# Start-up order of the fused cross-attention and MoE kernel: first loads, mask bias of batch 0, weight products, and first-use waits across all engines

A Trainium2 kernel in raw Bass, reviewed for correctness before it was run.

## The reference

~~~python
import numpy as np
import jax
import jax.numpy as jnp
def _softmax(x, axis=-1):
    return jax.nn.softmax(x, axis=axis)
def _gelu(x):
    return jax.nn.gelu(x, approximate=True)
def _silu(x):
    return jax.nn.silu(x)
def _sigmoid(x):
    return jax.nn.sigmoid(x)
def _layernorm(x, axis=-1, eps=1e-05):
    m = jnp.mean(x, axis=axis, keepdims=True)
    v = jnp.var(x, axis=axis, keepdims=True)
    return (x - m) / jnp.sqrt(v + eps)
def _scatter_add(tgt, idx, src, axis=0):
    return tgt.at[idx].add(src)
def _segment_sum(src, seg, n):
    return jax.ops.segment_sum(src, seg, n)
kernel_name = 'mk_xattn_ffn_d1_seqx_r8_6a6c9f'
def setup_inputs(seed: int=0):
    np.random.seed(seed)
    _w = jnp.asarray
    def _rec_inputs():
        import jax
        import jax.numpy as jnp
        _rk = jax.random.key(seed)
        x = -0.0003929 + 0.9999 * jax.random.normal(jax.random.fold_in(_rk, 1), (16, 256, 128), jnp.float32)
        _lenS = 256 - jax.random.randint(jax.random.fold_in(_rk, 7), (16,), 0, max(1, 256 // 4) + 1, jnp.int32)
        _lenS2 = 1601 - jax.random.randint(jax.random.fold_in(_rk, 8), (16,), 0, max(1, 1601 // 4) + 1, jnp.int32)
        _ctx_1024P = jax.random.normal(jax.random.fold_in(_rk, 11), (16, 16, 128), jnp.float32)
        _ctx_1024c = jax.random.dirichlet(jax.random.fold_in(_rk, 511), 0.3 * jnp.ones((16,), jnp.float32), (16, 1601))
        _ctx_1024t = jnp.einsum('bsk,bkd->bsd', _ctx_1024c, _ctx_1024P)
        _ctx_1024t = _ctx_1024t * jax.lax.rsqrt(jnp.mean(jnp.square(_ctx_1024t)) + 1e-12) * 0.953939
        ctx_1024 = 2.81802e-05 + 1.00001 * (_ctx_1024t + 0.3 * jax.random.normal(jax.random.fold_in(_rk, 611), (16, 1601, 128), jnp.float32))
        _validS = jnp.arange(256)[None, :] < _lenS[:, None]
        _validS2 = jnp.arange(1601)[None, :] < _lenS2[:, None]
        _causal = jnp.tril(jnp.ones((256, 256), dtype=bool))
        mask_BxS2_ik0 = jnp.where(jnp.broadcast_to(_validS2[:, :], (16, 1601)), 0, 1).astype(jnp.int32)
        return (x, ctx_1024, mask_BxS2_ik0)
    x, ctx_1024, mask_BxS2_ik0 = _rec_inputs()
    def _L0_xattn_setup():
        import jax, jax.numpy as jnp
        import numpy as np
        D = 128
        NEG = -1000000000.0
        key = jax.random.key(seed)
        ks = jax.random.split(key, 9)
        B, Lq, Lk, d = (8, 256, 256, D)
        s = 1.0 / np.sqrt(d)
        return {'hm_tokens': jax.random.normal(ks[0], (B, Lq, d), jnp.float32), 'text_tokens': jax.random.normal(ks[1], (B, Lk, d), jnp.float32), 'text_mask': jax.random.randint(ks[2], (B, Lk), 0, 2, jnp.int32), 'Wq': jax.random.normal(ks[3], (d, d), jnp.float32) * s, 'bq': jnp.zeros((d,), jnp.float32), 'Wk': jax.random.normal(ks[4], (d, d), jnp.float32) * s, 'bk': jnp.zeros((d,), jnp.float32), 'Wv': jax.random.normal(ks[5], (d, d), jnp.float32) * s, 'bv': jnp.zeros((d,), jnp.float32)}
    _L0_xattn_all = _L0_xattn_setup()
    _L0_xattn_in = {k: v for k, v in _L0_xattn_all.items() if k in ('Wq', 'bq', 'Wk', 'bk', 'Wv', 'bv')}
    del _L0_xattn_all
    def _L0_ffn_setup():
        import jax, jax.numpy as jnp
        import numpy as np
        DIM = 128
        HIDDEN = 256
        N_EXPERTS = 8
        TOP_K = 2
        EPS = 1e-06
        def rms_norm(x, scale, eps=EPS):
            ms = jnp.mean(jnp.square(x.astype(jnp.float32)), axis=-1, keepdims=True)
            s = scale.astype(jnp.float32) * jax.lax.rsqrt(ms + eps)
            return x * s.astype(x.dtype)
        def moe_linear(xf, ids, W):
            E = W.shape[0]
            out = jnp.zeros((xf.shape[0], W.shape[1]), dtype=xf.dtype)
            for e in range(E):
                out = out + jnp.where((ids == e)[:, None], xf @ W[e].T, 0.0)
            return out
        key = jax.random.key(seed)
        k1, k2, k3, k4 = jax.random.split(key, 4)
        x = jax.random.normal(k1, (4, 512, DIM), dtype=jnp.float32)
        norm_scale = jnp.ones((DIM,), dtype=jnp.float32)
        w_router = jax.random.normal(k2, (N_EXPERTS, DIM), dtype=jnp.float32) / np.sqrt(DIM)
        lim_up = np.sqrt(6.0 / (DIM + 2 * HIDDEN))
        w_up = jax.random.uniform(k3, (N_EXPERTS, 2 * HIDDEN, DIM), dtype=jnp.float32, minval=-lim_up, maxval=lim_up)
        lim_dn = np.sqrt(6.0 / (HIDDEN + DIM))
        w_down = jax.random.uniform(k4, (N_EXPERTS, DIM, HIDDEN), dtype=jnp.float32, minval=-lim_dn, maxval=lim_dn)
        return {'x': x, 'norm_scale': norm_scale, 'w_router': w_router, 'w_up': w_up, 'w_down': w_down}
    _L0_ffn_all = _L0_ffn_setup()
    _L0_ffn_in = {k: v for k, v in _L0_ffn_all.items() if k in ('norm_scale', 'w_router', 'w_up', 'w_down')}
    del _L0_ffn_all
    return {'x': x, 'ctx_1024': ctx_1024, 'mask_BxS2_ik0': mask_BxS2_ik0, 'L0_xattn_Wq': _L0_xattn_in['Wq'], 'L0_xattn_bq': _L0_xattn_in['bq'], 'L0_xattn_Wk': _L0_xattn_in['Wk'], 'L0_xattn_bk': _L0_xattn_in['bk'], 'L0_xattn_Wv': _L0_xattn_in['Wv'], 'L0_xattn_bv': _L0_xattn_in['bv'], 'L0_ffn_norm_scale': _L0_ffn_in['norm_scale'], 'L0_ffn_w_router': _L0_ffn_in['w_router'], 'L0_ffn_w_up': _L0_ffn_in['w_up'], 'L0_ffn_w_down': _L0_ffn_in['w_down']}
def reference(x, ctx_1024, mask_BxS2_ik0, L0_xattn_Wq, L0_xattn_bq, L0_xattn_Wk, L0_xattn_bk, L0_xattn_Wv, L0_xattn_bv, L0_ffn_norm_scale, L0_ffn_w_router, L0_ffn_w_up, L0_ffn_w_down):
    import jax
    import jax.numpy as jnp
    def _L0_xattn_ref(hm_tokens, text_tokens, text_mask, Wq, bq, Wk, bk, Wv, bv):
        import jax, jax.numpy as jnp
        import numpy as np
        D = 128
        NEG = -1000000000.0
        d = hm_tokens.shape[-1]
        Q = hm_tokens @ Wq + bq
        K = text_tokens @ Wk + bk
        V = text_tokens @ Wv + bv
        scores = jnp.einsum('bqd,bkd->bqk', Q, K) / jnp.sqrt(jnp.float32(d))
        scores = jnp.where(text_mask[:, None, :] == 0, jnp.float32(NEG), scores)
        attn = jax.nn.softmax(scores, axis=-1)
        return jnp.einsum('bqk,bkd->bqd', attn, V)
    def _L0_ffn_ref(x, norm_scale, w_router, w_up, w_down):
        import jax, jax.numpy as jnp
        import numpy as np
        DIM = 128
        HIDDEN = 256
        N_EXPERTS = 8
        TOP_K = 2
        EPS = 1e-06
        def rms_norm(x, scale, eps=EPS):
            ms = jnp.mean(jnp.square(x.astype(jnp.float32)), axis=-1, keepdims=True)
            s = scale.astype(jnp.float32) * jax.lax.rsqrt(ms + eps)
            return x * s.astype(x.dtype)
        def moe_linear(xf, ids, W):
            E = W.shape[0]
            out = jnp.zeros((xf.shape[0], W.shape[1]), dtype=xf.dtype)
            for e in range(E):
                out = out + jnp.where((ids == e)[:, None], xf @ W[e].T, 0.0)
            return out
        B, S, D = x.shape
        skip = x
        xn = rms_norm(x, norm_scale)
        scores = (xn @ w_router.T).astype(jnp.float32)
        scores_topk, idx = jax.lax.top_k(scores, TOP_K)
        weights = jax.nn.softmax(scores_topk, axis=-1)
        xf = jnp.broadcast_to(xn[..., None, :], (B, S, TOP_K, D)).reshape(-1, D)
        ids = idx.reshape(-1)
        up = moe_linear(xf, ids, w_up)
        u, gate = jnp.split(up, 2, axis=-1)
        h = u * jax.nn.silu(gate)
        down = moe_linear(h, ids, w_down)
        down = down.reshape(B, S, TOP_K, D)
        out = jnp.sum(down * weights[..., None].astype(down.dtype), axis=-2)
        return out + skip
    x = x + _L0_xattn_ref(_layernorm(x, axis=-1), ctx_1024, mask_BxS2_ik0, L0_xattn_Wq, L0_xattn_bq, L0_xattn_Wk, L0_xattn_bk, L0_xattn_Wv, L0_xattn_bv)
    x = x + _L0_ffn_ref(_layernorm(x, axis=-1), L0_ffn_norm_scale, L0_ffn_w_router, L0_ffn_w_up, L0_ffn_w_down)
    return x
_drawn_inputs = setup_inputs
def setup_inputs(seed=0):
    import zlib
    import numpy as np
    out = dict(_drawn_inputs(seed))
    spreads = {'L0_xattn_bq': (0.0, 0.357),
     'L0_xattn_bk': (0.0, 0.8),
     'L0_xattn_bv': (0.0, 0.1),
     'L0_ffn_norm_scale': (1.0, 0.2)}
    factors = {}
    for name, (base, spread) in spreads.items():
        noise = np.random.default_rng([zlib.crc32(name.encode()), seed]).standard_normal(out[name].shape)
        drawn = base * np.exp(spread * noise) if base else spread * noise
        out[name] = jnp.asarray(drawn.astype(out[name].dtype))
    for name, factor in factors.items():
        out[name] = (out[name] * factor).astype(out[name].dtype)
    return out
~~~

## The kernel before

This version passed the check below.

Parts that the change does not touch are left out, as marked.

~~~python
from contextlib import ExitStack
import concourse.bass as bass
from concourse import mybir
F32 = mybir.dt.float32
F32R = mybir.dt.float32r
I32 = mybir.dt.int32
U32 = mybir.dt.uint32
ALU = mybir.AluOpType
ACT = mybir.ActivationFunctionType
AX = mybir.AxisListType
P = 128
LN_EPS = 1e-5
RMS_EPS = 1e-6
MASKED = -(2.0 ** 100)
PADDED = -(2.0 ** 120)
LOWEST = -3.4e38
BANK = 512
def wait(eng, sem, value):
    if not isinstance(value, int) or value > 0:
        eng.wait_ge(sem, value)
def xattn_moe(nc, x, ctx_rows, ctx_cols, mask, wq_t, wk_t, wv, bq, bk, bv, norm_scale, w_router_t,
              w_up_t, w_down_t, out):
    B, SQ, D = x.shape
    SK = ctx_rows.shape[1]
    E, _, H2 = w_up_t.shape
    H = H2 // 2
    QT = SQ // P
    UNITS = B * QT
    SCORE_CHUNKS = 4
    CW = -(-SK // SCORE_CHUNKS)
    CW += CW % 2
    SKE = SCORE_CHUNKS * CW
    TOK = B * SQ
    KT = -(-SK // P)
    TAIL = SK - (KT - 1) * P
    GROUPS = -(-KT // 4)
    HC = H // P
    SCALE = float(D) ** -0.5
    assert D == P and QT == 2 and B % 2 == 0 and B >= 6 and GROUPS == 4 and CW <= BANK and TAIL < P and HC == 2 and E == 8
    PAIRS = B // 2
    RING = 4
    TOP_K = 2
    FIRST_UNITS = UNITS * 3 // 4
    PHASES = 2
    NB = TOP_K * UNITS + E - 1
    FULL = TOP_K * FIRST_UNITS - E + 1
    COVERED = FULL + 2 * (E - 1) + 1
    SEGMENTS = 3 * E
    REGION = (UNITS + 1) * P
    ROWS = E * REGION + (E - 1) * P
    W = D + 2
    KEPT = 8
    FILLS = 2 * E - 1
    XR = 12
    YR = 6
    ROOM = 24
    CH = 4
    LATE_SLOTS = [0, 2, 5, 8]
    LAST_RANK = 11
    FILL_LOAD = FULL - E - 4
    PART_LOAD = COVERED + 8
    SUM_STEP = COVERED + 10
    SUMMED_EARLY = 2
    STORED_EARLY = SUMMED_EARLY // 2
# ... lines 65 to 69 left out
    rows_in = nc.dram_tensor("rows_in", [ROWS, W], F32, kind="Internal").ap()
    parts = nc.dram_tensor("parts", [TOP_K * TOK + FILLS * P, D], F32, kind="Internal").ap()
    part_tiles = parts[0:TOP_K * TOK].rearrange("(p u c) d -> p u c d", p=P, c=TOP_K)
    mbias_dram = nc.dram_tensor("mbias_dram", [B, SK], F32, kind="Internal").ap()
    st = ExitStack()
    with st:
        def sb(name, shape, dt=F32):
            return st.enter_context(nc.sbuf_tensor(name, shape, dt))
        def sem(name):
            return st.enter_context(nc.semaphore(name))
# ... lines 80 to 177 left out
        ends_f = sb("ends_f", [P, PHASES, E])
        row_end = sb("row_end", [P, E], I32)
        owner = sb("owner", [P, NB], I32)
        start_row = sb("start_row", [P, NB], I32)
        blk_x = sb("blk_x", [P, XR, W])
        xt_high = sb("xt_high", [P, 2, P], F32R)
        xt_low = sb("xt_low", [P, 2, P], F32R)
        inner = mbias[:].rearrange("p a n -> p (a n)")[:, YR * D:YR * D + 4 * 2 * H].rearrange("p (s j h) -> p s j h", s=4, j=2)
        th, sg, hid, hid_t = inner[:, 0], inner[:, 1], inner[:, 2], inner[:, 3]
        blk_y = mbias[:].rearrange("p a n -> p (a n)")[:, 0:YR * D].rearrange("p (j d) -> p j d", j=YR)
        got = attention[:, 0:ROOM * TOP_K * D].rearrange("p (u c d) -> p u c d", u=ROOM, c=TOP_K)
        ps = st.enter_context(nc.psum_tensor("ps", [P, 8, BANK], F32))
        ps_scores = ps[:, 0:SCORE_CHUNKS, 0:CW]
        ps_turn = ps[:, 4:6, :]
        ps_o = ps[:, 6, :]
        ps_misc = ps[:, 7, :]
        RANK = 384
        s_consts_qk = sem("query_key_consts_loaded")
        s_consts = sem("other_consts_loaded")
        s_wdn = sem("down_weights_loaded")
        s_wup = sem("up_weights_loaded")
        s_wup_high = sem("up_weights_high")
        s_wup_low = sem("up_weights_low")
        s_mbias = [sem(f"mbias_loaded{j}") for j in range(2)]
        s_x = [sem(f"x_loaded{j}") for j in range(2)]
        s_ctx = [sem(f"ctx_loaded{j}") for j in range(2)]
        s_ctxt = sem("ctxt_loaded")
        s_ctxt_high = sem("ctxt_high")
        s_ctxt_low = sem("ctxt_low")
        s_mask = sem("mask_loaded")
        s_mrows = sem("mask_bias_made")
        s_mstore = sem("mask_bias_stored")
        s_stored = sem("stored")
        s_blk = [sem(f"block_rows_loaded{j}") for j in range(XR)]
        s_sent = [sem(f"block_result_scattered{j}") for j in range(XR)]
        s_scat = [sem(f"rows_scattered{j}") for j in range(KEPT)]
        s_fill = sem("row_ends_filled")
        s_got = [sem(f"parts_loaded{n}") for n in range(UNITS // CH)]
        s_pool = sem("pool_consts_set")
        s_ident = sem("ident_ready")
        s_xb = sem("x_plus_bv_ready")
# ... lines 219 to 229 left out
        s_xt = sem("xt_ready")
        s_wqk = sem("query_key_product_ready")
        s_gt = sem("gt_ready")
        s_rt = sem("rt_ready")
# ... lines 234 to 242 left out
        s_xtc = sem("xt_copied")
        s_wqkc = sem("query_key_product_copied")
        s_rtc = sem("rt_copied")
        s_e2 = sem("e2_ready")
# ... lines 247 to 249 left out
        s_th = sem("tanh_ready")
        s_iota = sem("iota_ready")
        s_moment_consts = sem("moment_consts_set")
        s_wr = sem("router_weights_scaled")
# ... lines 254 to 294 left out
        def is_unit(u):
            return not isinstance(u, int) or 0 <= u < UNITS
        def is_block(m):
            return not isinstance(m, int) or 0 <= m < NB
        def run(eng, slot, before_steps, step):
            for u in range(UNITS - 1):
# ... lines 301 to 307 left out
        def sent(eng, m):
            if m >= 0:
                eng.wait_ge(s_sent[m % XR], 16 * (m // XR + 1))
        @block.sync
        def _(sp):
            def load_x(b):
                wait(sp, s_xn1, b - 1)
                wait(sp, s_xb, b - 1)
                sp.dma_start(x_in[:, b % 2], x_tiles[b]).then_inc(s_x[b % 2], 16)
            def load(i, j):
                b = 2 * i + j
                wait(sp, s_ctxt_low, b)
                sp.dma_start(ctxt_in[:], ctx_cols[b]).then_inc(s_ctxt, 16)
                if isinstance(i, int) and b == 0:
                    sp.wait_ge(s_mstore, 16)
                wait(sp, s_max, QT * (b - 1))
                sp.dma_start(mbias[:, j, 0:SK], mbias_dram[b].partition_broadcast(P)).then_inc(s_mbias[j], 16)
                if b + 1 < B:
                    load_x(b + 1)
                wait(sp, s_pv, QT * (b - 1))
                sp.dma_start(ctx_sb[:, j, 0:KT - 1],
                             ctx_rows[b][0:(KT - 1) * P].rearrange("(t p) d -> p t d", p=P)).then_inc(s_ctx[j], 16)
                sp.dma_start(ctx_sb[0:TAIL, j, KT - 1], ctx_rows[b][(KT - 1) * P:SK]).then_inc(s_ctx[j], 16)
            def load_expert(e):
                wait(sp, s_wup_low, e)
                sp.dma_start(wup_in[:].unsqueeze(1), w_up_t[bass.ds(e, 1)].rearrange("e d h -> d e h")).then_inc(s_wup, 16)
                sp.dma_start(wdn_sb[:, bass.ds(e, 1)],
                             w_down_t[bass.ds(e, 1)].rearrange("e (c p) d -> p e c d", p=P)).then_inc(s_wdn, 16)
            sp.dma_start(mask_i, mask).then_inc(s_mask, 16)
            for dst, src in ((wqt_sb[:], wq_t), (wkt_sb[:], wk_t), (bq_col[:], bq), (bk_col[:], bk)):
                sp.dma_start(dst, src).then_inc(s_consts_qk, 16)
            load_x(0)
            load(0, 0)
            for dst, src in ((wv_sb[:], wv), (wr_in[:], w_router_t), (bv_rows[:], bv.partition_broadcast(P)),
                             (norm_col[:], norm_scale)):
                sp.dma_start(dst, src).then_inc(s_consts, 16)
            load(0, 1)
            load_expert(0)
            for b in range(2, B):
                load(b // 2, b % 2)
                if b % 2 == 1:
                    load_expert(b // 2)
            end_regs = [sp.alloc_register(f"row_end{e}") for e in range(E)]
            start_regs = [sp.alloc_register(f"start_row{k}") for k in range(CH)]
            def fill_rest():
                sp.wait_ge(s_filler, 2)
                sp.dma_start(rows_in[E * REGION:ROWS].rearrange("(n p) w -> p n w", p=P), filler[:, E:FILLS]).then_inc(s_fill, 16)
            def fill_end(e):
                if e == 0:
                    sp.wait_ge(s_owner, 2)
                    sp.load(end_regs, row_end[0:1])
                row = sp.snap(end_regs[e], min_val=0, max_val=E * REGION - P)
                sp.dma_start(rows_in[bass.ds(row, P)], filler[:, e]).then_inc(s_fill, 16)
# ... lines 361 to 363 left out
            def load_block(m):
# ... lines 365 to 371 left out
                if k == 0 or m == FULL:
                    n = min(CH - k, (FULL if m < FULL else NB) - m)
                    sp.load(start_regs[k:k + n], start_row[0:1, m:m + n])
                sent(sp, m - XR)
                row = sp.snap(start_regs[k], min_val=0, max_val=ROWS - P)
# ... lines 377 to 407 left out
        N_CONSTS = 4 * 16
        @block.gpsimd
        def _(pool):
            def make_xb(i, j):
# ... lines 412 to 417 left out
                last.then_inc(s_xb, 1)
            def rstd_of_x(i, j):
                pool.wait_ge(s_ve1, 2 * i + j + 1)
                wait(pool, s_xn1, 2 * i + j)
                pool.tensor_tensor(rstd1[:], ve1[:], minus_half[:], ALU.pow).then_inc(s_rs1, 1)
            def coefficients(i, k):
                u = 4 * i + k
                if is_unit(u - 1):
# ... lines 426 to 431 left out
                    pool.wait_ge(s_mm, u)
                    pool.tensor_tensor(shift2[:, j], rstd2[:, j], minus_mean[:].broadcast_to([P, 2]), ALU.mult)
                    pool.tensor_tensor(scale2[:, j], rstd2[:, j, 0:1], ones[:, 0:1], ALU.add).then_inc(s_coef, 1)
            def count_batch(b):
# ... lines 436 to 444 left out
            def name_results(b):
                r = 2 * b % KEPT
                pool.wait_ge(s_xn2, 2 * b + 2)
                pool.iota(kept[:, r:r + 2, :, D].bitcast(I32), pattern=[[TOP_K, 2], [1, TOP_K]], base=2 * b * TOP_K,
                          channel_multiplier=TOP_K * UNITS).then_inc(s_ids, 1)
            def scatter(n):
# ... lines 451 to 458 left out
            for part in (ctxt_high, ctxt_low):
                pool.memset(part[:, :, SK:SKE].bitcast(F32), 0.0).then_inc(s_pad, 1)
            pool.memset(mbias[:, :, SK:SKE], PADDED).then_inc(s_pad, 1)
            pool.memset(ident[:], 0.0).then_inc(s_pool, 1)
            pool.memset(xn1[:, :, :, D:D + 1], 1.0).then_inc(s_ones1, 1)
            pool.memset(minus_half[:], -0.5).then_inc(s_pool, 1)
            pool.memset(ve_mul[:, 0:1], 1.0).then_inc(s_moment_consts, 1)
            pool.memset(ve_mul[:, 1:2], 1.0 + RMS_EPS).then_inc(s_moment_consts, 1)
            pool.memset(ve_add[:, 0:1], LN_EPS).then_inc(s_moment_consts, 1)
            pool.memset(ve_add[:, 1:2], RMS_EPS * LN_EPS).then_inc(s_moment_consts, 1)
            pool.iota(iota_i[:], pattern=[[1, E]], base=0, channel_multiplier=0).then_inc(s_pool, 1)
            pool.wait_ge(s_pool, 3)
            pool.affine_select(out=ident[:], in_=ident[:], compare_op=ALU.not_equal, fill=1.0, base=0,
                               pattern=[[-1, P]], channel_multiplier=1).then_inc(s_ident, 1)
            pool.tensor_copy(iota_f[:], iota_i[:]).then_inc(s_iota, 1)
            rstd_of_x(0, 0)
            rstd_of_x(0, 1)
            pool.memset(filler[:], 0.0).then_inc(s_filler, 1)
            pool.memset(ones[:], 1.0).then_inc(s_tables, 1)
            pool.iota(count_i[:], pattern=[[1, NB]], base=0, channel_multiplier=0).then_inc(s_tables, 1)
            pool.iota(region_i[:], pattern=[[REGION // P, E]], base=0, channel_multiplier=0).then_inc(s_tables, 1)
            pool.iota(limit_i[:], pattern=[[REGION, E], [P, UNITS]], base=0, channel_multiplier=0).then_inc(s_tables, 1)
            pool.iota(regions_i[:, 0:SEGMENTS], pattern=[[0, 3], [REGION, E]], base=0,
                      channel_multiplier=0).then_inc(s_tables, 1)
            pool.iota(regions_i[:, SEGMENTS:SEGMENTS + 1], pattern=[[0, 1]], base=E * REGION,
                      channel_multiplier=0).then_inc(s_tables, 1)
            pool.memset(starts[:], 0.0).then_inc(s_tables, 1)
            pool.memset(begins[:], 0.0).then_inc(s_tables, 1)
            pool.wait_ge(s_filler, 1)
            pool.iota(filler[:, :, D].bitcast(I32), pattern=[[P, FILLS]], base=TOP_K * TOK,
                      channel_multiplier=1).then_inc(s_filler, 1)
            pool.wait_ge(s_tables, 8)
            pool.affine_select(out=before[:], in_=ones[:], compare_op=ALU.is_gt, fill=0.0, base=0,
                               pattern=[[1, P]], channel_multiplier=-1).then_inc(s_tables, 1)
            pool.tensor_copy(count_f[:], count_i[:]).then_inc(s_tables, 1)
            pool.tensor_copy(ones_r[:], ones[:]).then_inc(s_tables, 1)
            pool.tensor_copy(seen[:, 0], region_i[:]).then_inc(s_tables, 1)
            pool.tensor_copy(limit[:], limit_i[:]).then_inc(s_tables, 1)
            pool.tensor_copy(regions[:], regions_i[:]).then_inc(s_tables, 1)
            pool.wait_ge(s_tables, 14)
            pool.tensor_copy(before_r[:], before[:]).then_inc(s_tables, 1)
            pool.wait_ge(s_consts, N_CONSTS)
            make_xb(0, 0)
            def slot(u):
                b = u // 2
                coefficients(u // 4, u % 4)
                if u % 2 == 0:
                    if b >= 3:
                        scatter(4 * (b - 3))
                    if b >= 2:
                        count_batch(b - 2)
                        name_results(b - 2)
                    if b >= 3 and u != 2 * B + 2:
                        scatter(4 * (b - 3) + 1)
                else:
                    if b + 2 < B:
                        rstd_of_x((b + 2) // 2, b % 2)
                    if b + 1 < B:
                        make_xb((b + 1) // 2, (b + 1) % 2)
# ... lines 518 to 520 left out
            def send_result(m):
                pool.wait_ge(s_y2, m + 1)
                pool.indirect_dma_start(parts, bass.IndirectOffsetOnAxis(ap=blk_x[:, m % XR, D:D + 1].bitcast(I32), axis=0),
                                        blk_y[:, m % YR], None).then_inc(s_sent[m % XR], 16)
            for u in range(UNITS - 1):
# ... lines 526 to 534 left out
                        scatter(TOP_K * (UNITS - 4) + 1 + n)
                if m == LAST_RANK:
                    for n in range(2 * TOP_K):
                        scatter(TOP_K * (UNITS - 2) + n)
                send_result(m)
        @block.scalar
        def _(act):
            act.wait_ge(s_pool, 3)
            act.activation(warm[:], minus_half[:, 0:1], ACT.Exp)
            act.wait_ge(s_mrows, 1)
            act.dma_start(mbias_dram, mbias_rows).then_inc(s_mstore, 16)
            act.wait_ge(s_consts_qk, N_CONSTS)
            def prep_xt(i, j):
                b = 2 * i + j
                act.wait_ge(s_xt, b + 1)
                wait(act, s_gt, b)
                act.activation(xt_sb[:], ps_misc[:, 0:SQ], ACT.Copy).then_inc(s_xtc, 1)
            def norm_unit(u):
                act.wait_ge(s_coef, u + 1)
                if u >= KEPT:
                    act.wait_ge(s_scat[u % KEPT], 16 * TOP_K * (u // KEPT))
                act.activation(kept[:, u % KEPT, :, 0:D], x1[:, u % RING:u % RING + 1].broadcast_to([P, TOP_K, D]),
                               ACT.Identity, bias=shift2[:, u % 2, 1:2], scale=rstd2[:, u % 2, 1:2]).then_inc(s_xn2, 1)
            def add_skip(u):
                act.activation(base_all[:, u], x1[:, u % RING], ACT.Identity, bias=shift2[:, u % 2, 0:1],
                               scale=scale2[:, u % 2]).then_inc(s_base, 1)
            def exp_unit(i, k):
                u = 4 * i + k
                act.wait_ge(s_ebias, u + 1)
                wait(act, s_turned, GROUPS * (u - 1))
                wait(act, s_rsum, u - 3)
                act.activation(probs[:, k % 2], scores[:, 0:SK], ACT.Exp, bias=ebias[:, k:k + 1], scale=SCALE,
                               accum_out=esum[:, k:k + 1]).then_inc(s_exp, 1)
            def copy_turned_row(u):
                act.wait_ge(s_rt, u + 1)
                wait(act, s_logits, u - 1)
                act.activation(xnt[:, u % 2], ps_misc[:, 0:P], ACT.Copy).then_inc(s_rtc, 1)
            def copy_probs_t(u, g):
                act.wait_ge(s_turned, GROUPS * u + g + 1)
                if g == 0:
                    wait(act, s_pv, u)
                act.activation(probs_t[:, g * BANK:(g + 1) * BANK], ps_turn[:, g % 2], ACT.Copy).then_inc(s_pt_act, 1)
            def copy_o(u):
                act.wait_ge(s_pv, u + 1)
# ... lines 579 to 584 left out
            def even_slot(i, k):
                u = 4 * i + k
                if is_unit(u + 2):
                    prep_xt(*((i, 1) if k == 0 else (i + 1, 0)))
                if is_unit(u):
                    copy_probs_t(u, 0)
# ... lines 591 to 596 left out
                if is_unit(u - 2):
                    add_skip(u - 2)
                if k == 2 and is_unit(u):
                    split_up_weights(i)
                if is_unit(u + 1):
# ... lines 602 to 606 left out
            def odd_slot(i, k):
# ... lines 608 to 618 left out
                if is_unit(u + 3):
                    split_ctxt(i + 1, k // 2)
                if is_unit(u + 1):
                    exp_unit(*((i, k + 1) if k < 3 else (i + 1, 0)))
# ... lines 623 to 626 left out
            def slot(i, k):
                (even_slot, odd_slot)[k % 2](i, k)
            def split_ctxt(i, j):
                b = 2 * i + j
                act.wait_ge(s_ctxt, 16 * (b + 1))
                wait(act, s_scores, QT * (b - 1))
                act.activation(ctxt_high[:, j, 0:SK], ctxt_in[:], ACT.Copy).then_inc(s_ctxt_high, 1)
            def split_up_weights(e):
                act.wait_ge(s_wup, 16 * (e + 1))
                if e == 0:
                    act.wait_ge(s_consts, N_CONSTS)
                act.activation(wup_high[:, bass.ds(e, 1)], wup_in[:].unsqueeze(1), ACT.Copy,
                               scale=norm_col[:]).then_inc(s_wup_high, 1)
            prep_xt(0, 0)
            split_ctxt(0, 0)
            exp_unit(0, 0)
            split_ctxt(0, 1)
            def block_xt(m):
                act.wait_ge(s_bxt, m + 1)
                wait(act, s_up, m - 1)
                act.activation(xt_high[:, m % 2], ps[:, 0, 0:P], ACT.Copy).then_inc(s_xt_high, 1)
            def step(m):
                if is_block(m + 1):
                    block_xt(m + 1)
                if is_block(m):
# ... lines 652 to 666 left out
        def _(dve):
# ... lines 668 to 691 left out
            def gt_first(i, j):
                b = 2 * i + j
                dve.wait_ge(s_gt, b + 1)
                wait(dve, s_scores, QT * (b - 1))
                dve.tensor_scalar(gt_high[:, j], ps_misc[:, 0:SQ], side_sb[:, 0:1], None, ALU.add).then_inc(s_gth, 1)
            def gt_second(i, j):
                b = 2 * i + j
# ... lines 699 to 710 left out
            def maximum(i, k):
                u = 4 * i + k
                j = k // 2
                dve.wait_ge(s_scores, u + 1)
                dve.wait_ge(s_mbias[j], 16 * (i + 1))
                wait(dve, s_exp, u)
                take_waits(1)
# ... lines 718 to 721 left out
            def bias_sum(i, k):
# ... lines 723 to 726 left out
                dve.tensor_scalar(smax2[:, k:k + 1], smax[:, k:k + 1], qbk[:, j, k % 2:k % 2 + 1], -SCALE, ALU.add,
                                  ALU.mult).then_inc(s_max2, 1)
            def bias(i, k):
                u = 4 * i + k
                dve.wait_ge(s_max2, u + 1)
                dve.scalar_tensor_tensor(ebias[:, k:k + 1], qbk[:, k // 2, k % 2:k % 2 + 1], SCALE, smax2[:, k:k + 1],
                                         ALU.mult, ALU.add).then_inc(s_ebias, 1)
            def post_sum(i, kk):
                u = 4 * i + kk
# ... lines 736 to 755 left out
            def ln2_var(i, kk):
# ... lines 757 to 759 left out
                if u == 0:
                    dve.wait_ge(s_moment_consts, 4)
                dve.scalar_tensor_tensor(ve2[:], ve_mul[:], mv2[:, 1:2], ve_add[:], ALU.mult, ALU.add).then_inc(s_ve2, 1)
                wait(dve, s_coef, u)
                dve.tensor_scalar(minus_mean[:], mv2[:, 0:1], -1.0, None, ALU.mult).then_inc(s_mm, 1)
            def best(i, kk):
                dve.wait_ge(s_logits, 4 * i + kk + 1)
                take_waits(3)
                dve.max(top[:], ps_misc[:, 0:E]).then_inc(s_top, 1)
            def best_index(i, kk):
                dve.wait_ge(s_top, 4 * i + kk + 1)
                take_waits(4)
                dve.max_index(top_i[:], top[:], ps_misc[:, 0:E]).then_inc(s_lg, 1)
            def best_difference(i, kk):
                wait(dve, s_e2, 4 * i + kk)
# ... lines 775 to 783 left out
            def gates_hot(i, kk):
                u = 4 * i + kk
                dve.wait_ge(s_topf, u + 1)
                dve.tensor_tensor(hot[:, :, u], iota_f[:].unsqueeze(1).broadcast_to([P, TOP_K, E]),
                                  top_f[:, kk % 2].unsqueeze(2).broadcast_to([P, TOP_K, E]), ALU.is_equal).then_inc(s_hot, 1)
            def gates_first(i, kk):
                dve.wait_ge(s_den, 4 * i + kk + 1)
                dve.wait_ge(s_xn2, 4 * i + kk + 1)
                dve.reciprocal(unit_gates(i, kk)[:, 0:1], den[:]).then_inc(s_w1, 1)
            def gates_second(i, kk):
                dve.wait_ge(s_w1, 4 * i + kk + 1)
                w = unit_gates(i, kk)
                dve.tensor_tensor(w[:, 1:2], w[:, 0:1], e2[:, kk % 2], ALU.mult).then_inc(s_gates, 1)
            def split_ctxt(i, j):
                b = 2 * i + j
                dve.wait_ge(s_ctxt_high, b + 1)
# ... lines 800 to 802 left out
            def split_up_weights(e):
                dve.wait_ge(s_wup_high, e + 1)
                dve.scalar_tensor_tensor(wup_low[:, bass.ds(e, 1)], wup_in[:].unsqueeze(1), norm_col[:],
                                         wup_high[:, bass.ds(e, 1)].bitcast(F32), ALU.mult, ALU.subtract).then_inc(s_wup_low, 1)
            def last_probs_t(i, k):
                u = 4 * i + k
                dve.wait_ge(s_turned, GROUPS * (u + 1))
                wait(dve, s_pv, u)
                dve.tensor_copy(probs_t[0:TAIL, (KT - 1) * P:KT * P],
                                ps_turn[0:TAIL, (GROUPS - 1) % 2, 0:P]).then_inc(s_pt_dve, 1)
            def even_slot(i, k):
                u = 4 * i + k
# ... lines 815 to 859 left out
            def odd_slot(i, k):
# ... lines 861 to 895 left out
                if is_unit(u - 2):
                    best_difference(i, k - 2)
                    best_number(i, k - 2)
                if k == 3 and is_unit(u + 1):
                    split_up_weights(i)
                if is_unit(u + 3):
                    ln1_norm(i + 1, k // 2)
                if u >= 5:
                    find_places((u - 5) // 2)
                if u == FIRST_UNITS + 5:
                    table_rows(0, FULL, E)
            def slot(i, k):
                (even_slot, odd_slot)[k % 2](i, k)
            dve.wait_ge(s_mask, 16)
            dve.tensor_scalar(mbias_rows, mask_i, 0, MASKED, ALU.is_equal, ALU.mult).then_inc(s_mrows, 1)
            dve.wait_ge(s_iota, 1)
            def ln1(i, j):
                ln1_stats(i, j)
                ln1_moments(i, j)
                ln1_var(i, j)
                ln1_norm(i, j)
            dve.wait_ge(s_wqk, 1)
            dve.tensor_copy(wqk_sb[:], ps_misc[:, 0:D])
            dve.tensor_copy(wqbk_rows[:], ps_misc[:, D:2 * D + 1])
            dve.tensor_copy(side_sb[:], ps_misc[:, 2 * D + 1:2 * D + 2]).then_inc(s_wqkc, 1)
            ln1(0, 0)
            dve.wait_ge(s_pad, 3)
            gt_first(0, 0)
            gt_second(0, 0)
            dve.wait_ge(s_ones1, 1)
            query_bias(0, 0)
            split_ctxt(0, 0)
            maximum(0, 0)
            bias_sum(0, 0)
            bias(0, 0)
            ln1(0, 1)
            dve.wait_ge(s_consts, N_CONSTS)
            dve.tensor_scalar(wr_sb[:], wr_in[:], norm_col[:], None, ALU.mult).then_inc(s_wr, 1)
            planned = [0]
            def then(instruction):
                planned[0] += 1
                instruction.then_inc(s_plan, 1)
                dve.wait_ge(s_plan, planned[0])
            def find_places(b):
                us = slice(2 * b, 2 * b + 2)
                dve.wait_ge(s_rank, b + 1)
                if 2 * b + 2 in (FIRST_UNITS, UNITS):
                    g = 0 if 2 * b + 2 == FIRST_UNITS else 1
                    then(dve.tensor_copy(ends_f[:, g], ps_misc[:, RANK + 2 * E:RANK + 3 * E]))
                spots = ps_misc[:, RANK:RANK + 2 * E].rearrange("p (u e) -> p u e", u=2)
                dve.tensor_tensor(spot_k[:], hot[:, :, us], spots.unsqueeze(1).broadcast_to([P, TOP_K, 2, E]),
                                  ALU.mult).then_inc(s_spot, 1)
                dve.wait_ge(s_spot, b + 1)
                dve.tensor_reduce(place_f[:], spot_k[:], AX.X, ALU.add).then_inc(s_summed, 1)
                dve.wait_ge(s_summed, b + 1)
                dve.tensor_copy(place[:, :, us], place_f[:]).then_inc(s_place, 1)
            def reach(n, ends, units, first, compare):
                shape = [P, E, units]
                then(dve.tensor_tensor(filled[:, :, 0:units], ends.unsqueeze(2).broadcast_to(shape),
                                       limit[:, :, first:first + units], compare))
                return dve.tensor_reduce(reached[:, n], filled[:, :, 0:units], AX.X, ALU.add)
            def order_segments(n):
                then(dve.tensor_tensor_scan(begins[:, 1:n + 1], ones[:, 0:n], segments[:, 0:n], 0.0, ALU.mult, ALU.add))
                then(dve.tensor_tensor(offsets[:, 0:n + 1], starts[:, 0:n + 1], begins[:, 0:n + 1], ALU.subtract))
                then(dve.scalar_tensor_tensor(offsets[:, 0:n + 1], offsets[:, 0:n + 1], float(P), regions[:, 0:n + 1], ALU.mult,
                                              ALU.add))
                then(dve.tensor_tensor(jump[:, 0:n], offsets[:, 1:n + 1], offsets[:, 0:n], ALU.subtract))
# ... lines 963 to 1012 left out
            def step(m):
                if is_block(m + 1):
                    split_block(m + 1)
                if is_block(m):
                    dve.wait_ge(s_th, m + 1)
                    dve.scalar_tensor_tensor(sg[:, m % 2], th[:, m % 2], 1.0, ps[:, 2 + m % 2, H:H2], ALU.add,
                                             ALU.mult).then_inc(s_sg, 1)
                    dve.wait_ge(s_sg, m + 1)
                    wait(dve, s_ht, m - 1)
                    dve.scalar_tensor_tensor(hid[:, m % 2], sg[:, m % 2], 0.5, ps[:, 2 + m % 2, 0:H], ALU.mult,
                                             ALU.mult).then_inc(s_h, 1)
                if m == LAST_RANK + 1:
                    find_places(B - 1)
# ... lines 1026 to 1038 left out
        def _(pe):
            pe.wait_ge(s_consts_qk, N_CONSTS)
            pe.wait_ge(s_pad, 3)
            pe.wait_ge(s_ident, 1)
            def prep_xt(i, j):
                b = 2 * i + j
                pe.wait_ge(s_xn1, b + 1)
# ... lines 1046 to 1051 left out
            def prep_gt(i, j):
                b = 2 * i + j
                pe.wait_ge(s_xtc, b + 1)
                pe.matmul(ps_misc[:, 0:SQ], wqk_sb[:], xt_sb[:], start=True, stop=True).then_inc(s_gt, 1)
            def score(i, k, chunks):
                u = 4 * i + k
# ... lines 1058 to 1069 left out
            def turn(i, k, g):
# ... lines 1071 to 1075 left out
                else:
                    pe.wait_ge(s_pt_act, 3 * u + g - 1)
                for t in range(4 * g, min(4 * g + 4, KT)):
                    n = batch_part(t)
                    last = pe.transpose(ps_turn[0:n, g % 2, (t - 4 * g) * P:(t - 4 * g + 1) * P],
                                        probs[:, k % 2, t * P:t * P + n], ident[:])
                last.then_inc(s_turned, 1)
            def times_ctx(i, k, g):
                u = 4 * i + k
                j = k // 2
                if g == 0:
                    pe.wait_ge(s_ctx[j], 32 * (i + 1))
                    wait(pe, s_x1, u)
                if g < GROUPS - 1:
                    pe.wait_ge(s_pt_act, 3 * u + g + 1)
                else:
                    pe.wait_ge(s_pt_dve, u + 1)
                for t in range(4 * g, min(4 * g + 4, KT)):
                    n = batch_part(t)
                    last = pe.matmul(ps_o[:, 0:P], ctx_sb[0:n, j, t], probs_t[0:n, t * P:(t + 1) * P],
                                     start=t == 0, stop=t == KT - 1)
                if g == GROUPS - 1:
                    last.then_inc(s_pv, 1)
            def route(i, kk):
                pe.wait_ge(s_rtc, 4 * i + kk + 1)
                pe.matmul(ps_misc[:, 0:E], xnt[:, kk % 2], wr_sb[:], start=True, stop=True).then_inc(s_logits, 1)
            def turn_row(u):
                pe.wait_ge(s_xn2, u + 1)
                wait(pe, s_lg, u)
                if u % 2 == 0:
                    if is_unit(u + 4):
                        pe.wait_ge(s_gtc, u // 2 + 3)
                    wait(pe, s_spot, u // 2 - 1)
                pe.transpose(ps_misc[:, 0:P], kept[:, u % KEPT, 0, 0:D], ident[:]).then_inc(s_rt, 1)
            def attend(u):
                pe.wait_ge(s_ot, u + 1)
                pe.matmul(ps_o[:, 0:D], o_t[:, u % 2], wv_sb[:], start=True, stop=True).then_inc(s_attn, 1)
            def even_slot(i, k):
                u = 4 * i + k
                nxt = (i, 1) if k == 0 else (i + 1, 0)
                first, second = range(SCORE_CHUNKS // 2), range(SCORE_CHUNKS // 2, SCORE_CHUNKS)
                if is_unit(u + 1):
                    score(i, k + 1, first)
                if is_unit(u + 2):
                    prep_xt(*nxt)
                if is_unit(u - 1):
                    attend(u - 1)
# ... lines 1123 to 1164 left out
                    turn(i, k, 3)
                    times_ctx(i, k, 1)
                    times_ctx(i, k, 2)
                if u >= 5:
                    rank_batch((u - 5) // 2)
                if is_unit(u):
                    times_ctx(i, k, 3)
            def slot(i, k):
                (even_slot, odd_slot)[k % 2](i, k)
            pe.matmul(ps_misc[:, 0:D], wqt_sb[:], wkt_sb[:], start=True, stop=True)
            pe.matmul(ps_misc[:, D:2 * D], bk_col[:].broadcast_to([P, P]), wqt_sb[:], start=True, stop=True)
            pe.matmul(ps_misc[:, 2 * D:2 * D + 1], bq_col[:].broadcast_to([P, P]), bk_col[:], start=True, stop=True)
            pe.matmul(ps_misc[:, 2 * D + 1:2 * D + 2], wkt_sb[:], bq_col[:], start=True, stop=True).then_inc(s_wqk, 1)
            pe.wait_ge(s_wqkc, 1)
            prep_xt(0, 0)
            prep_gt(0, 0)
            score(0, 0, range(SCORE_CHUNKS))
            pe.wait_ge(s_consts, N_CONSTS)
            pe.wait_ge(s_wr, 1)
            def rank_batch(b):
                at = 2 * b
                if b == 0:
                    pe.wait_ge(s_tables, 15)
                pe.wait_ge(s_seen, 2 * b + 2)
                pe.wait_ge(s_lg, min(2 * b + 4, UNITS))
                spots = ps_misc[:, RANK:RANK + 2 * E]
                pe.matmul(spots, before_r[:], both[:, 2 * b:2 * b + 2].rearrange("p u e -> p (u e)"), start=True, stop=False)
                last = pe.matmul(spots, ones_r[:], seen[:, at:at + 2].rearrange("p u e -> p (u e)"), start=False, stop=True)
                if 2 * b + 2 in (FIRST_UNITS, UNITS):
                    last = pe.matmul(ps_misc[:, RANK + 2 * E:RANK + 3 * E], ones_r[:], seen[:, at + 2], start=True, stop=True)
                last.then_inc(s_rank, 1)
            def turn_block(m):
# ... lines 1197 to 1200 left out
            def load_owners(m):
                n = min(CH, NB - m)
                k = m % (2 * CH)
                pe.load(owner_regs[k:k + n], owner[0:1, m:m + n])
            def expert(m):
                return pe.snap(owner_regs[m % (2 * CH)], min_val=0, max_val=E - 1)
            def step(m):
# ... lines 1208 to 1211 left out
                if is_block(m):
# ... lines 1213 to 1215 left out
                    products = ((xt_high, wup_high), (xt_high, wup_low), (xt_low, wup_high))
                    for n, (rows, weights) in enumerate(products):
                        last = pe.matmul(ps[:, 2 + m % 2], rows[:, m % 2],
                                         weights[:, bass.ds(e, 1)].rearrange("p a h -> p (a h)"), start=n == 0,
                                         stop=n == len(products) - 1)
                    last.then_inc(s_up, 1)
                    if m % CH == CH - 1 and is_block(m + 1):
                        load_owners(m + 1)
                if is_block(m - 2):
# ... lines 1225 to 1253 left out
def kernel(x, ctx_1024, mask_BxS2_ik0, L0_xattn_Wq, L0_xattn_bq, L0_xattn_Wk, L0_xattn_bk, L0_xattn_Wv,
# ... lines 1255 to 1277 left out
    aps = [nc.dram_tensor(n, a.shape, mybir.dt.from_np(a.dtype), kind="ExternalInput").ap() for n, a in arrays.items()]
    out = nc.dram_tensor("out", arrays["x"].shape, F32, kind="ExternalOutput").ap()
# ... lines 1280 to 1283 left out
~~~

## The change

The change shortens the time before the first attention unit can start. Batch 0 no longer waits for the mask bias to go out to DRAM and back: its mask row is broadcast straight into `mbias[:, 0]` and turned into a bias in place. The query/key weight products move to a `ps_turn` bank, so that the first layernorm and transpose can run beside them. Waits for constants that are needed only later (`s_consts`, `s_wr`, `s_iota`, `s_mstore`) move down, to or towards the place of first use.

~~~diff
--- before.py
+++ after.py
@@ -205,8 +205,9 @@
         s_ctxt_high = sem("ctxt_high")
         s_ctxt_low = sem("ctxt_low")
         s_mask = sem("mask_loaded")
         s_mrows = sem("mask_bias_made")
+        s_mfirst = sem("first_mask_bias_made")
         s_mstore = sem("mask_bias_stored")
         s_stored = sem("stored")
         s_blk = [sem(f"block_rows_loaded{j}") for j in range(XR)]
         s_sent = [sem(f"block_result_scattered{j}") for j in range(XR)]
@@ -313,39 +314,43 @@
             def load_x(b):
                 wait(sp, s_xn1, b - 1)
                 wait(sp, s_xb, b - 1)
                 sp.dma_start(x_in[:, b % 2], x_tiles[b]).then_inc(s_x[b % 2], 16)
-            def load(i, j):
-                b = 2 * i + j
+            def load_columns(b):
                 wait(sp, s_ctxt_low, b)
                 sp.dma_start(ctxt_in[:], ctx_cols[b]).then_inc(s_ctxt, 16)
-                if isinstance(i, int) and b == 0:
+            def load_mask_bias(b):
+                if b == 1:
                     sp.wait_ge(s_mstore, 16)
                 wait(sp, s_max, QT * (b - 1))
-                sp.dma_start(mbias[:, j, 0:SK], mbias_dram[b].partition_broadcast(P)).then_inc(s_mbias[j], 16)
-                if b + 1 < B:
-                    load_x(b + 1)
+                sp.dma_start(mbias[:, b % 2, 0:SK], mbias_dram[b].partition_broadcast(P)).then_inc(s_mbias[b % 2], 16)
+            def load_rows(b):
                 wait(sp, s_pv, QT * (b - 1))
-                sp.dma_start(ctx_sb[:, j, 0:KT - 1],
-                             ctx_rows[b][0:(KT - 1) * P].rearrange("(t p) d -> p t d", p=P)).then_inc(s_ctx[j], 16)
-                sp.dma_start(ctx_sb[0:TAIL, j, KT - 1], ctx_rows[b][(KT - 1) * P:SK]).then_inc(s_ctx[j], 16)
+                sp.dma_start(ctx_sb[:, b % 2, 0:KT - 1],
+                             ctx_rows[b][0:(KT - 1) * P].rearrange("(t p) d -> p t d", p=P)).then_inc(s_ctx[b % 2], 16)
+                sp.dma_start(ctx_sb[0:TAIL, b % 2, KT - 1], ctx_rows[b][(KT - 1) * P:SK]).then_inc(s_ctx[b % 2], 16)
             def load_expert(e):
                 wait(sp, s_wup_low, e)
                 sp.dma_start(wup_in[:].unsqueeze(1), w_up_t[bass.ds(e, 1)].rearrange("e d h -> d e h")).then_inc(s_wup, 16)
                 sp.dma_start(wdn_sb[:, bass.ds(e, 1)],
                              w_down_t[bass.ds(e, 1)].rearrange("e (c p) d -> p e c d", p=P)).then_inc(s_wdn, 16)
-            sp.dma_start(mask_i, mask).then_inc(s_mask, 16)
+            load_x(0)
             for dst, src in ((wqt_sb[:], wq_t), (wkt_sb[:], wk_t), (bq_col[:], bq), (bk_col[:], bk)):
                 sp.dma_start(dst, src).then_inc(s_consts_qk, 16)
-            load_x(0)
-            load(0, 0)
+            load_columns(0)
+            sp.dma_start(mbias[:, 0, 0:SK].bitcast(I32), mask[0].partition_broadcast(P)).then_inc(s_mbias[0], 16)
+            sp.dma_start(mask_i, mask).then_inc(s_mask, 16)
+            load_x(1)
+            load_rows(0)
             for dst, src in ((wv_sb[:], wv), (wr_in[:], w_router_t), (bv_rows[:], bv.partition_broadcast(P)),
                              (norm_col[:], norm_scale)):
                 sp.dma_start(dst, src).then_inc(s_consts, 16)
-            load(0, 1)
-            load_expert(0)
-            for b in range(2, B):
-                load(b // 2, b % 2)
+            for b in range(1, B):
+                load_columns(b)
+                load_mask_bias(b)
+                if b + 1 < B:
+                    load_x(b + 1)
+                load_rows(b)
                 if b % 2 == 1:
                     load_expert(b // 2)
             end_regs = [sp.alloc_register(f"row_end{e}") for e in range(E)]
             start_regs = [sp.alloc_register(f"start_row{k}") for k in range(CH)]
@@ -471,9 +476,8 @@
             pool.affine_select(out=ident[:], in_=ident[:], compare_op=ALU.not_equal, fill=1.0, base=0,
                                pattern=[[-1, P]], channel_multiplier=1).then_inc(s_ident, 1)
             pool.tensor_copy(iota_f[:], iota_i[:]).then_inc(s_iota, 1)
             rstd_of_x(0, 0)
-            rstd_of_x(0, 1)
             pool.memset(filler[:], 0.0).then_inc(s_filler, 1)
             pool.memset(ones[:], 1.0).then_inc(s_tables, 1)
             pool.iota(count_i[:], pattern=[[1, NB]], base=0, channel_multiplier=0).then_inc(s_tables, 1)
             pool.iota(region_i[:], pattern=[[REGION // P, E]], base=0, channel_multiplier=0).then_inc(s_tables, 1)
@@ -496,8 +500,9 @@
             pool.tensor_copy(limit[:], limit_i[:]).then_inc(s_tables, 1)
             pool.tensor_copy(regions[:], regions_i[:]).then_inc(s_tables, 1)
             pool.wait_ge(s_tables, 14)
             pool.tensor_copy(before_r[:], before[:]).then_inc(s_tables, 1)
+            rstd_of_x(0, 1)
             pool.wait_ge(s_consts, N_CONSTS)
             make_xb(0, 0)
             def slot(u):
                 b = u // 2
@@ -540,11 +545,8 @@
         @block.scalar
         def _(act):
             act.wait_ge(s_pool, 3)
             act.activation(warm[:], minus_half[:, 0:1], ACT.Exp)
-            act.wait_ge(s_mrows, 1)
-            act.dma_start(mbias_dram, mbias_rows).then_inc(s_mstore, 16)
-            act.wait_ge(s_consts_qk, N_CONSTS)
             def prep_xt(i, j):
                 b = 2 * i + j
                 act.wait_ge(s_xt, b + 1)
                 wait(act, s_gt, b)
@@ -562,8 +564,10 @@
                 u = 4 * i + k
                 act.wait_ge(s_ebias, u + 1)
                 wait(act, s_turned, GROUPS * (u - 1))
                 wait(act, s_rsum, u - 3)
+                if u == 1:
+                    act.wait_ge(s_mstore, 16)
                 act.activation(probs[:, k % 2], scores[:, 0:SK], ACT.Exp, bias=ebias[:, k:k + 1], scale=SCALE,
                                accum_out=esum[:, k:k + 1]).then_inc(s_exp, 1)
             def copy_turned_row(u):
                 act.wait_ge(s_rt, u + 1)
@@ -638,8 +642,10 @@
                 act.activation(wup_high[:, bass.ds(e, 1)], wup_in[:].unsqueeze(1), ACT.Copy,
                                scale=norm_col[:]).then_inc(s_wup_high, 1)
             prep_xt(0, 0)
             split_ctxt(0, 0)
+            act.wait_ge(s_mrows, 1)
+            act.dma_start(mbias_dram, mbias_rows).then_inc(s_mstore, 16)
             exp_unit(0, 0)
             split_ctxt(0, 1)
             def block_xt(m):
                 act.wait_ge(s_bxt, m + 1)
@@ -905,31 +911,35 @@
                 if u == FIRST_UNITS + 5:
                     table_rows(0, FULL, E)
             def slot(i, k):
                 (even_slot, odd_slot)[k % 2](i, k)
-            dve.wait_ge(s_mask, 16)
-            dve.tensor_scalar(mbias_rows, mask_i, 0, MASKED, ALU.is_equal, ALU.mult).then_inc(s_mrows, 1)
-            dve.wait_ge(s_iota, 1)
             def ln1(i, j):
                 ln1_stats(i, j)
                 ln1_moments(i, j)
                 ln1_var(i, j)
                 ln1_norm(i, j)
+            ln1(0, 0)
             dve.wait_ge(s_wqk, 1)
-            dve.tensor_copy(wqk_sb[:], ps_misc[:, 0:D])
-            dve.tensor_copy(wqbk_rows[:], ps_misc[:, D:2 * D + 1])
-            dve.tensor_copy(side_sb[:], ps_misc[:, 2 * D + 1:2 * D + 2]).then_inc(s_wqkc, 1)
-            ln1(0, 0)
+            dve.tensor_copy(wqk_sb[:], ps_turn[:, 0, 0:D])
+            dve.tensor_copy(wqbk_rows[:], ps_turn[:, 0, D:2 * D + 1])
+            dve.tensor_copy(side_sb[:], ps_turn[:, 0, 2 * D + 1:2 * D + 2]).then_inc(s_wqkc, 1)
             dve.wait_ge(s_pad, 3)
             gt_first(0, 0)
             gt_second(0, 0)
+            split_ctxt(0, 0)
+            dve.wait_ge(s_mbias[0], 16)
+            dve.tensor_scalar(mbias[:, 0, 0:SK], mbias[:, 0, 0:SK].bitcast(I32), 0, MASKED, ALU.is_equal,
+                              ALU.mult).then_inc(s_mfirst, 1)
+            dve.wait_ge(s_mask, 16)
+            dve.tensor_scalar(mbias_rows, mask_i, 0, MASKED, ALU.is_equal, ALU.mult).then_inc(s_mrows, 1)
             dve.wait_ge(s_ones1, 1)
             query_bias(0, 0)
-            split_ctxt(0, 0)
+            dve.wait_ge(s_mfirst, 1)
             maximum(0, 0)
             bias_sum(0, 0)
             bias(0, 0)
             ln1(0, 1)
+            dve.wait_ge(s_iota, 1)
             dve.wait_ge(s_consts, N_CONSTS)
             dve.tensor_scalar(wr_sb[:], wr_in[:], norm_col[:], None, ALU.mult).then_inc(s_wr, 1)
             planned = [0]
             def then(instruction):
@@ -1097,8 +1107,10 @@
                 if g == GROUPS - 1:
                     last.then_inc(s_pv, 1)
             def route(i, kk):
                 pe.wait_ge(s_rtc, 4 * i + kk + 1)
+                if 4 * i + kk == 0:
+                    pe.wait_ge(s_wr, 1)
                 pe.matmul(ps_misc[:, 0:E], xnt[:, kk % 2], wr_sb[:], start=True, stop=True).then_inc(s_logits, 1)
             def turn_row(u):
                 pe.wait_ge(s_xn2, u + 1)
                 wait(pe, s_lg, u)
@@ -1108,8 +1120,10 @@
                     wait(pe, s_spot, u // 2 - 1)
                 pe.transpose(ps_misc[:, 0:P], kept[:, u % KEPT, 0, 0:D], ident[:]).then_inc(s_rt, 1)
             def attend(u):
                 pe.wait_ge(s_ot, u + 1)
+                if u == 0:
+                    pe.wait_ge(s_consts, N_CONSTS)
                 pe.matmul(ps_o[:, 0:D], o_t[:, u % 2], wv_sb[:], start=True, stop=True).then_inc(s_attn, 1)
             def even_slot(i, k):
                 u = 4 * i + k
                 nxt = (i, 1) if k == 0 else (i + 1, 0)
@@ -1170,18 +1184,17 @@
                 if is_unit(u):
                     times_ctx(i, k, 3)
             def slot(i, k):
                 (even_slot, odd_slot)[k % 2](i, k)
-            pe.matmul(ps_misc[:, 0:D], wqt_sb[:], wkt_sb[:], start=True, stop=True)
-            pe.matmul(ps_misc[:, D:2 * D], bk_col[:].broadcast_to([P, P]), wqt_sb[:], start=True, stop=True)
-            pe.matmul(ps_misc[:, 2 * D:2 * D + 1], bq_col[:].broadcast_to([P, P]), bk_col[:], start=True, stop=True)
-            pe.matmul(ps_misc[:, 2 * D + 1:2 * D + 2], wkt_sb[:], bq_col[:], start=True, stop=True).then_inc(s_wqk, 1)
+            weights = ps_turn[:, 0]
+            pe.matmul(weights[:, 0:D], wqt_sb[:], wkt_sb[:], start=True, stop=True)
+            pe.matmul(weights[:, D:2 * D], bk_col[:].broadcast_to([P, P]), wqt_sb[:], start=True, stop=True)
+            pe.matmul(weights[:, 2 * D:2 * D + 1], bq_col[:].broadcast_to([P, P]), bk_col[:], start=True, stop=True)
+            pe.matmul(weights[:, 2 * D + 1:2 * D + 2], wkt_sb[:], bq_col[:], start=True, stop=True).then_inc(s_wqk, 1)
+            prep_xt(0, 0)
             pe.wait_ge(s_wqkc, 1)
-            prep_xt(0, 0)
             prep_gt(0, 0)
             score(0, 0, range(SCORE_CHUNKS))
-            pe.wait_ge(s_consts, N_CONSTS)
-            pe.wait_ge(s_wr, 1)
             def rank_batch(b):
                 at = 2 * b
                 if b == 0:
                     pe.wait_ge(s_tables, 15)
~~~

## The check

The check is the build for the chip, then a run in the instruction-level simulator with its race detector on. The run must end, and the outputs must be finite and agree with the reference within bounds. The ways it can end:

A. it passes
B. a data race: two accesses to the same memory (SBUF, PSUM or DRAM) that nothing orders, a PSUM bank conflict among them
C. a semaphore race: a wait that different increments can meet, or an increment or clear that is not ordered with a wait and can change what the wait sees
D. deadlock or hang: instructions wait on each other for ever, whether the build finds the cycle, the simulator stops, or the run times out
E. NaN or inf turns up in an output or on the way
F. wrong values: finite, but they differ from the reference by more than the check allows
G. a read of memory that was never written or still holds another tile's data, or an access out of bounds
H. the build refuses the kernel: no space, an operand or instruction that the hardware rules do not allow, or a check of the builder such as low-precision accumulation
I. the chip stops the program with an error

## The review, before the run

**Mask bias, batch 0.** SP writes `mbias[:, 0, 0:SK].bitcast(I32)` and raises `s_mbias[0]` to 16. DVE waits for 16, converts in place and raises `s_mfirst`. `dve.wait_ge(s_mfirst, 1)` stands before `maximum(0, 0)`.
- The conversion reads and writes the same addresses, so neither read port runs into the other's writes.
- The pad columns SK:SKE come from the Pool memset, are disjoint, and are covered by `dve.wait_ge(s_pad, 3)`.
- The direct load replaces the earlier batch-0 increment, so `16 * (i + 1)` in `maximum` still fits. Batch 2 reuses the slot only after `s_max` reaches 2.
- Source and destination are both int32, so the SP queue does no cast. The arithmetic is the old formula.

**Mask bias, other batches.** DVE makes `mbias_rows` after `s_mask`, ACT stores it after `s_mrows`, and SP waits for `s_mstore` at `b == 1`. One wait covers all later reads of `mbias_dram`.

**Where `mask_i` and `mbias_rows` live.** This is the least trusted place. They are views whose definitions are not shown. Previously `maximum(0, 0)` came after the whole store, so any alias with `scores` or `probs` was safe. Now only two orders remain. ACT waits for `s_mrows` before `exp_unit(0, 0)`, and `if u == 1: act.wait_ge(s_mstore, 16)` guards `probs[:, 1]`. That fits `mask_i` in `probs[:, 0]` and `mbias_rows` in `probs[:, 1]`, or both in slot 1. A view of `ctxt_high[:, 0]`, or `mbias_rows` inside `scores`, would race. The explicit `u == 1` wait suggests that the layout was consulted.

**Weight products in bank 4.** PE writes `ps_turn[:, 0]`, DVE copies it out after `s_wqk`, and `s_wqkc` rises on the last copy.
- PE transposes into `ps_misc` (bank 7) meanwhile, a different bank, so there is no collision.
- Bank 4 is next written by `turn(0, 0, 0)`, which follows `pe.wait_ge(s_wqkc, 1)` in PE order.
- `wqk_sb` is first read in `prep_gt(0, 0)`, after that wait.
- `side_sb` and `wqbk_rows` are read on DVE after its wait for `s_gt`, which now follows `s_wqkc` through PE.
- Each of the four products uses `start=True` on its own columns and none accumulates, so the cleared written-bits do no harm.

**Deadlock trace.**
- DVE `ln1(0, 0)` needs only `s_x[0]` and Pool's `rstd_of_x(0, 0)`.
- PE's `prep_xt(0, 0)` needs `s_xn1`; ACT then copies and PE makes `s_gt`.
- DVE's earlier `split_ctxt(0, 0)` needs `s_ctxt_high`. ACT produces that before its `s_mrows` wait, so there is no cycle.
- The scores follow, then `maximum`, `bias` and `exp_unit(0, 0)`.
- `ln1(0, 1)` needs `s_x[1]` and Pool's second `rstd_of_x`. Pool reaches it after table work that waits only on Pool itself.
- SP at `b = 1` needs `s_ctxt_low` 1, `s_mstore` 16, `s_xn1` 1 and `s_xb` 1. The last needs `s_consts`, issued before the loop.

**Removed waits.**
- PE uses `wv_sb` first in `attend` with `u == 0` and `wr_sb` first in `route` with `4 * i + kk == 0`. Both are guarded, and the slots run over Python integers.
- ACT shows no reader of the query/key constants, and its first work follows `s_xt`.
- `iota_f` is first needed in `gates_hot`, after the moved `s_iota` wait.
- `xn1`'s ones column keeps its `s_ones1` wait.
- PE used to sit behind `s_wr` before slot 0. It now depends on `score`'s own wait for `s_max` and on the `gt` completion. Later units have always had these waits.

**Counts.** `s_x`, `s_ctx`, `s_ctxt`, `s_consts` and `s_rs1` keep their increments per batch. `s_mfirst` has one increment and one wait. `s_mstore` has one producer and two waits at its full value. One more semaphore should fit.

A 86%, B 6%, C 1%, D 2%, E 1%, F 1%, G 1%, H 1.5%, I 0.5%.

Forecast: A

## The result

The version passed the check. It also gave the right result on a Trainium2 chip.

## Which parts matter

Each of these was run through the same check:

- the change without its part at lines 917 to 932 (from `dve.wait_ge(s_wqk, 1)`) of the kernel before: read memory that it had not written, or went out of bounds ("RuntimeError: Attempt to read data for psum tensor ps (id: 1) accessed memory that's uninitialized")
- the change without its part at lines 1101 to 1183 (from `pe.matmul(ps_misc[:, 0:E], xnt[:, kk % 2], wr_sb[:], start=True, stop=`) of the kernel before: read memory that it had not written, or went out of bounds ("RuntimeError: Attempt to read data for psum tensor ps (id: 1) accessed memory that's uninitialized")

## Why

**Weight products in another bank.** PE now writes the four products to `weights = ps_turn[:, 0]`, which is bank 4 of `ps`. DVE copies them out after `dve.wait_ge(s_wqk, 1)`, and the last copy raises `s_wqkc`. The two runs with a part left out decide this place.
- Without the DVE part, DVE reads `ps_misc[:, 0:D]`, a bank that no product went to.
- Without the PE part, the products go to `ps_misc` and DVE reads `ps_turn[:, 0, 0:D]`, which nothing has written yet.
- Both runs stopped on uninitialized data in `ps`. The two parts hold the two halves of one move, beside other edits that these runs do not test.

The move is what lets `prep_xt(0, 0)` stand above `pe.wait_ge(s_wqkc, 1)`. `prep_xt` fills the part of `ps_misc` that ACT reads as `ps_misc[:, 0:SQ]`. With the products still there, it could overwrite them before DVE had copied them (not run). `prep_gt(0, 0)`, which reads `wqk_sb`, stays below the wait. Bank 4 is next written by `turn`, later still in PE's order.

The four products share a bank, and each has `start=True`. The Trainium skill, page "PSUM — Partial Sum Buffer", says that such a start clears written-bits and not data. Each product is one matmul on its own columns, so nothing is lost.

**Start-up without a cycle.** On DVE, `gt_first(0, 0)` waits for `s_gt`, and the `mbias_rows` conversion that raises `s_mrows` now comes after it. `s_gt` comes from PE's `prep_gt`, which waits for `s_xtc` from ACT's `prep_xt(0, 0)`. ACT's `act.wait_ge(s_mrows, 1)` now stands below `prep_xt(0, 0)` and `split_ctxt(0, 0)`, so ACT has supplied `s_xtc` and `s_ctxt_high` before it waits. Had that wait stayed at the head of ACT's program, ACT would wait for DVE, DVE for PE, and PE for an ACT instruction behind the wait (not run).

The other engines fit. SP issues `load_x(1)`, both mask loads and the late constants before its loop, so `ln1(0, 1)` and Pool's `make_xb(0, 0)` need nothing from the trip `b = 1`. That trip's `load_x(2)` waits for one `s_xn1` and one `s_xb`.

**Batch 0's mask bias.** SP loads integers into `mbias[:, 0, 0:SK]` and raises `s_mbias[0]` to 16. DVE waits for 16 and converts them in place, element for element at one address. The load replaces the old first load of that semaphore, so batch 2 still brings it to 32, which `16 * (i + 1)` asks for at `i = 1`.

`dve.wait_ge(s_mfirst, 1)` stands before `maximum(0, 0)`. The Trainium skill, page "VectorE: DVE Perf Modes", says that program order alone does not make a read after a write safe on this engine. It is the one wait for the semaphore that the conversion raises; dropping it was not run.

**The stored mask rows.** SP waits for `s_mstore` at `b == 1`, before its first read of `mbias_dram`, and runs in order after that. ACT waits for it in `exp_unit` at `u == 1`. What that second wait protects depends on where `mbias_rows` lives, which is among the lines left out. The race detector's silence covers the layout as built. Whether dropping the wait would race was not run.

**Waits moved to first use.** `attend` waits for `s_consts` at `u == 0` before `wv_sb`. `route` waits for `s_wr` at its first unit before `wr_sb`. The run without the PE part also restored the old early waits, so it does not test these guards one by one.

## On a chip

The result states that this version also gave the right result on a Trainium2 chip, so for that run nothing stayed open. The overlap of PE and VectorE on PSUM matters on a chip, and the check's race detector looks for a bank conflict too: the Trainium skill, page "PSUM — Partial Sum Buffer", says that a collision on one bank and quadrant raises an error and spoils data. By the code, the transposes in bank 7 and the copies out of bank 4 keep apart.

## The review in hindsight

The forecast was right. A central step was the trace of bank 4: PE writes it, DVE copies it after `s_wqk`, and PE's transposes go to bank 7 meanwhile. Both runs with a part left out bear on exactly this pairing of writer and reader.

The deadlock trace reached the right end but is thin at one point. It closes the `s_mrows` question with `split_ctxt(0, 0)` alone. The longer chain, from DVE's `gt_first` through `s_gt` and `s_xtc` to ACT's `prep_xt(0, 0)`, also depends on ACT's `s_mrows` wait having moved down. The review lists those steps without saying so.

The doubt about `mask_i` and `mbias_rows` was fair, because their definitions are among the lines left out. It was rightly given as the place of least trust, and the passing check settles it for this layout.

## What to carry to other kernels

When a result moves to another PSUM bank, match every writer and reader of the old place and the new one: in both runs with one half left out, the reader met a bank that had not been written. When start-up work is reordered, follow each wait that moved through every engine's program order. Where an instruction reads what an earlier one on VectorE wrote, look for a semaphore wait between the two, since program order alone is not enough.
